# A change to a kernel

A Trainium2 kernel in raw Bass. Each change is traced through the code before it is run; then its result is given, and at the end why.

## The inputs

From the reference program:

~~~python
kernel_name = 'mk_flamingo_gated_d4_seqx_r8_4cd68b'
~~~

The reference program's inputs, by name, type and shape:

~~~text
x: float32 [16, 128, 128]
ctx_1024: float32 [16, 128, 128]
mask_1x1xSxS2_ik0: int32 [1, 1, 128, 128]
g_xattn: float32 [4]
g_ffn: float32 [4]
L0_ffn_Wr: float32 [128, 8]
L0_ffn_Wg: float32 [8, 128, 256]
L0_ffn_Wu: float32 [8, 128, 256]
L0_ffn_Wd: float32 [8, 256, 128]
L1_xattn_hW: float32 [128, 128]
L1_xattn_hb: float32 [128]
L1_xattn_cW: float32 [128, 128]
L1_xattn_cb: float32 [128]
L1_xattn_qW: float32 [128, 128]
L1_xattn_qb: float32 [128]
L1_xattn_kW: float32 [128, 128]
L1_xattn_kb: float32 [128]
L1_xattn_vW: float32 [128, 128]
L1_xattn_vb: float32 [128]
L1_xattn_oW: float32 [128, 128]
L1_xattn_ob: float32 [128]
L1_ffn_router_w: float32 [16, 128]
L1_ffn_bias: float32 [16]
L1_ffn_gate_w: float32 [16, 128, 128]
L1_ffn_up_w: float32 [16, 128, 128]
L1_ffn_down_w: float32 [16, 128, 128]
L1_ffn_sh_gate_w: float32 [128, 256]
L1_ffn_sh_up_w: float32 [128, 256]
L1_ffn_sh_down_w: float32 [256, 128]
L2_xattn_Wq: float32 [128, 128]
L2_xattn_bq: float32 [128]
L2_xattn_Wk: float32 [128, 128]
L2_xattn_bk: float32 [128]
L2_xattn_Wv: float32 [128, 128]
L2_xattn_bv: float32 [128]
L2_xattn_Wo: float32 [128, 128]
L2_xattn_bo: float32 [128]
L2_ffn_slot_init: float32 [64, 128]
L2_ffn_slot_scale: float32 [64, 1]
L2_ffn_w1: float32 [64, 256]
L2_ffn_b1: float32 [64]
L2_ffn_w2: float32 [64, 64]
L2_ffn_b2: float32 [64]
L2_ffn_gru_wih: float32 [384, 128]
L2_ffn_gru_whh: float32 [384, 128]
L2_ffn_gru_bih: float32 [384]
L2_ffn_gru_bhh: float32 [384]
L2_ffn_wv: float32 [128, 128]
L2_ffn_bv: float32 [128]
L2_ffn_wo: float32 [128, 128]
L2_ffn_bo: float32 [128]
L2_ffn_tau: float32 [1]
L3_xattn_w_q: float32 [128, 128]
L3_xattn_b_q: float32 [128]
L3_xattn_w_k: float32 [128, 128]
L3_xattn_b_k: float32 [128]
L3_xattn_w_v: float32 [128, 128]
L3_xattn_b_v: float32 [128]
L3_xattn_w_o: float32 [128, 128]
L3_xattn_b_o: float32 [128]
L3_ffn_gate_w: float32 [32, 128]
L3_ffn_gate_bias: float32 [32]
L3_ffn_w_gate: float32 [32, 64, 128]
L3_ffn_w_up: float32 [32, 64, 128]
L3_ffn_w_down: float32 [32, 128, 64]
L3_ffn_sh_gate: float32 [128, 128]
L3_ffn_sh_up: float32 [128, 128]
L3_ffn_sh_down: float32 [128, 128]
~~~

## The kernel

This version passes the check below. Parts that the changes do not touch are left out, as marked.

~~~python
from contextlib import ExitStack
import numpy as np
import concourse.bass as bass
from concourse import mybir
F32 = mybir.dt.float32
BF16 = mybir.dt.bfloat16
I32 = mybir.dt.int32
ALU = mybir.AluOpType
ACT = mybir.ActivationFunctionType
AX = mybir.AxisListType
P = 128
NB = 16
GB = 4
NG = NB // GB
TG = GB * P
PHASES = 8
LN_EPS = 1e-5
LOWEST = -3.0e38
TAKEN = 3.0e38
# ... lines 20 to 26 stand in the diff
SLOT_TOP = 8
MOE = {
    1: dict(E=8, F=256, SH=0, K=2, GK=0),
    3: dict(E=16, F=128, SH=256, K=4, GK=2),
    7: dict(E=32, F=64, SH=128, K=8, GK=4),
}
for _m in MOE.values():
    _m["NR"] = _m["E"] * _m["F"] // P
# ... lines 35 to 41 stand in the diff
    hW=(P, P), qWT=(P, P), cW=(P, P), kWT=(P, P), vWT=(P, P), oWT=(P, P),
    hb=(P, 1), qb=(P, 1), cb=(P, 1), kb=(P, 1), vb=(P, 1), ob=(P, 1),
    Wr1=(P, 8), Wr3=(P, 16), Wr7=(P, 32), rb3=(P, 16), rb7=(P, 32),
    Wq4=(P, HEAD_TILES * P), Wk4=(P, HEAD_TILES * P), Wv4=(P, P), Wo4=(P, P),
    bq4=(P, HEAD_TILES), bk4=(P, HEAD_TILES), bv4=(P, 1), bo4=(P, 1),
    Wq6=(P, HEAD_TILES * P), Wk6=(P, HEAD_TILES * P), Wv6=(P, P), Wo6=(P, P),
    bq6=(P, HEAD_TILES), bk6=(P, HEAD_TILES), bv6=(P, 1), bo6=(P, 1),
    slot_init=(SLOTS, P), slot_scale=(SLOTS, 1), w1x=(P, SLOT_HID), w1m=(P, SLOT_HID),
# ... lines 50 to 56 stand in the diff
        at[name] = (rows, n, cols)
        n += cols
    return at, n
SMALL_AT, SMALL_N = columns(SMALL)
CONST_AT, CONST_N = columns(CONST)
SEL_AT, SEL_N = {}, P
for _p, _m in MOE.items():
# ... lines 64 to 67 left out
        self.eng, self.sem, self.n = eng, sem, 0
    def add(self, instruction):
        instruction.then_inc(self.sem, 1)
        self.n += 1
        return self.n
    def settle(self, n=None):
        self.eng.wait_ge(self.sem, self.n if n is None else n)
# ... lines 75 to 79 left out
def build(nc, small_d, const_d, constb_d, x_d, ctx_d, mask_d, moe_d, out_d, phases=PHASES):
    last = NG * phases
    with ExitStack() as ctx:
        def sb(name, shape, dt=F32):
            return ctx.enter_context(nc.sbuf_tensor(name, shape, dt))
        sems = {}
        def sem(name):
            if name not in sems:
                sems[name] = ctx.enter_context(nc.semaphore(name))
            return sems[name]
        T = ctx.enter_context(nc.psum_tensor("T", [P, TG], F32))
        Y = ctx.enter_context(nc.psum_tensor("Y", [P, TG], F32))
        B = [ctx.enter_context(nc.psum_tensor(f"B{i}", [P, TG], F32)) for i in range(6)]
        X = sb("X", [P, NB * P])
        CT = sb("CT", [P, NB * P])
        small = sb("small", [P, SMALL_N])
# ... lines 96 to 103 stand in the diff
        def K(name):
            rows, at, cols = CONST_AT[name]
            return const[0:rows, at:at + cols]
        ident = K("ident")
        identb = constb[:, 0:P]
        xhat = [sb(f"xhat{i}", [P, TG]) for i in range(2)]
        xhat_t = [sb(f"xhat_t{i}", [P, TG]) for i in range(2)]
        cg = [sb(f"cg{i}", [P, TG]) for i in range(2)]
        ysb = sb("ysb", [P, TG])
        tgate = sb("tgate", [P, PHASES])
        ybias = sb("ybias", [P, PHASES])
        stats = sb("stats", [P, GB, 6])
        mv = sb("mv", [P, GB, 2])
# ... lines 117 to 123 stand in the diff
            def tile(self, shape):
# ... lines 125 to 131 stand in the diff
                    a = a.rearrange("p (a b c) -> p a b c", a=shape[1], b=shape[2])
                return a
        def token_tile(g, j):
            return X[:, bass.ds(g * TG + j * P, P)]
        def norm(dve, st, g, s):
# ... lines 137 to 145 left out
            for j in range(GB):
                ins = nc.vector.tensor_scalar(xhat[h][:, j * P:(j + 1) * P], token_tile(g, j),
                                              mv[:, j, 0:1], rstd[:, j:j + 1], ALU.subtract, ALU.mult)
            ins.then_inc(sem("xhat_ready"), 1)
        def finish_dve(dve, g, s):
            dve.wait_ge(sem("yt_ready"), s)
            nc.vector.tensor_tensor(X[:, bass.ds(g * TG, TG)], X[:, bass.ds(g * TG, TG)], T[:],
                                    ALU.add).then_inc(sem("x_updated"), 1)
            dve.wait_ge(sem("x_updated"), s)
        def finish_pe(pe, s):
            pe.wait_ge(sem("xhat_t_ready"), s + 1)
            pe.wait_ge(sem("ysb_ready"), s)
            for j in range(GB):
                ins = nc.tensor.transpose(T[:, j * P:(j + 1) * P], ysb[:, j * P:(j + 1) * P], ident)
            ins.then_inc(sem("yt_ready"), 1)
        def norm_pe(pe, s, h):
# ... lines 162 to 164 left out
            elif s == 1:
                pe.wait_ge(sem("xhat_t_ready"), s)
            for j in range(GB):
                ins = nc.tensor.transpose(T[:, j * P:(j + 1) * P], xhat[h][:, j * P:(j + 1) * P], ident)
            ins.then_inc(sem("xt_ready"), 1)
        def norm_act(act, s, h):
            act.wait_ge(sem("xt_ready"), s + 1)
            nc.scalar.copy(xhat_t[h][:], T[:]).then_inc(sem("xhat_t_ready"), 1)
        def result_act(act, p, s):
            act.wait_ge(sem("y_ready"), s + 1)
            if not isinstance(s, int) or s > 0:
                act.wait_ge(sem("yt_ready"), s)
            nc.scalar.activation(ysb[:], Y[:], ACT.Identity, bias=ybias[:, p:p + 1],
                                 scale=tgate[:, p:p + 1]).then_inc(sem("ysb_ready"), 1)
        def stages(eng, p, st=None):
            if st:
                st.restart()
            with eng.Fori(0, NG // 2) as r:
                for g, before, after, h in ((2 * r, r * -2 + 3, 2 * r + 1, 0), (2 * r + 1, 2 * r, r * -2 + 2, 1)):
                    yield g, before, after, h
                    if st:
# ... lines 186 to 194 stand in the diff
                    kt = CT[:, g * TG + j * P:g * TG + (j + 1) * P]
                    ins = nc.tensor.matmul(B[h][:, j * P:(j + 1) * P], kt, kt, start=True, stop=True)
                ins.then_inc(sem("p0_scores"), 1)
# ... lines 198 to 201 left out
                if g > 0:
                    pe.wait_ge(sem("ysb_ready"), g)
                for j in range(GB):
                    o, q = Y[:, j * P:(j + 1) * P], xhat[h][:, j * P:(j + 1) * P]
                    nc.tensor.matmul(o, q, sm[h][:, j * P:(j + 1) * P], start=True, stop=False)
                    ins = nc.tensor.matmul(o, q, ident, start=False, stop=True)
                ins.then_inc(sem("y_ready"), 1)
                norm_pe(pe, g + 1, 1 - h)
        def p0_dve(dve, st):
            for g in range(NG):
# ... lines 212 to 214 left out
                if g >= 2:
                    dve.wait_ge(sem("y_ready"), g - 1)
                nc.vector.tensor_tensor(
                    sm[h][:].rearrange("p (j t) -> p j t", j=GB),
                    B[h][:].rearrange("p (j t) -> p j t", j=GB),
# ... lines 220 to 225 stand in the diff
                result_act(act, 0, g)
                norm_act(act, g + 1, (g + 1) % 2)
        wqh = sb("wqh", [P, P])
# ... lines 229 to 243 left out
        def setup_pe(pe):
            pe.wait_ge(sem("small_loaded"), 16)
            mm = nc.tensor.matmul
            mm(B[2][:, 0:P], S("hW"), S("qWT"), start=True, stop=True)
            mm(B[2][:, P:2 * P], S("cW"), S("kWT"), start=True, stop=True)
            mm(B[2][:, 2 * P:3 * P], S("cW"), S("vWT"), start=True, stop=True)
            mm(B[2][:, 3 * P:4 * P], S("wv"), S("woT"), start=True, stop=True)
            mm(B[3][:, 0:1], S("qWT"), S("hb"), start=True, stop=True)
            mm(B[3][:, 1:2], S("kWT"), S("cb"), start=True, stop=True)
            mm(B[3][:, 2:3], S("vWT"), S("cb"), start=True, stop=True)
            mm(B[3][:, 3:4], S("Wo4"), S("bv4"), start=True, stop=True)
            mm(B[3][:, 4:5], S("woT"), S("bv5"), start=True, stop=True)
            mm(B[3][:, 5:6], S("Wo6"), S("bv6"), start=True, stop=True).then_inc(sem("setup_mm"), 1)
# ... lines 257 to 265 left out
            mm(B[4][:, P:P + 1], S("oWT"), bcols[:, 2:3], start=True, stop=True).then_inc(sem("setup_mm"), 1)
        def setup_dve(dve, st):
            st.restart()
            v = nc.vector
            dve.wait_ge(sem("small_loaded"), 16)
            st.add(v.memset(mean_w[:], 1.0 / SLOTS))
            v.tensor_scalar(slots[:], S("slot_init"), S("slot_scale"), None, ALU.mult).then_inc(sem("setup_slots"), 1)
# ... lines 273 to 275 left out
            for k, b in enumerate(("qb", "kb", "vb", "bo4", "bo5", "bo6")):
                st.add(v.tensor_tensor(bcols[:, k:k + 1], B[3][:, k:k + 1], S(b), ALU.add))
            st.add(v.tensor_tensor(brz[:], S("bih", 0, 2), S("bhh", 0, 2), ALU.add))
            st.add(v.tensor_scalar(rtau[:], S("tau"), -1.0, None, ALU.mult))
            st.settle()
            st.add(v.tensor_tensor(rtau[:], rtau[:], S("tau"), ALU.max))
# ... lines 282 to 284 left out
            st.add(v.reciprocal(rtau[:], rtau[:]))
# ... lines 286 to 291 left out
            st.add(v.tensor_tensor(b1x[:], B[5][0:SLOT_HID, 0:1], S("b1"), ALU.add))
            for c in range(2):
                st.add(v.tensor_scalar(gh_rz[:, c, :], B[5][:, SLOTS * (c + 1):SLOTS * (c + 2)],
                                       brz[:, c:c + 1], None, ALU.add))
            st.add(v.tensor_scalar(gh_n[:], B[5][:, 3 * SLOTS:4 * SLOTS], S("bhh", 2, 3), None, ALU.add))
            st.add(v.tensor_tensor(bcols[:, 6:7], B[4][:, P:P + 1], S("ob"), ALU.add))
# ... lines 298 to 303 stand in the diff
            st.settle()
            v.engine_nop().then_inc(sem("setup_done"), 1)
        area1 = Area()
        su = [area1.tile([P, TG]) for i in range(RING)]
        sh = [area1.tile([P, TG]) for i in range(2)]
        sg = [area1.tile([P, TG]) for i in range(2)]
        hh = [area1.tile([P, TG]) for i in range(3)]
        cw_t = sb("cw_t", [96, TG], BF16)
        parts = sb("parts", [P, GB, 96], BF16)
        route = {}
        for p, m in MOE.items():
            E, NGR = m["E"], m["E"] // m["EG"]
            t = dict(
                vals=sb(f"vals{p}", [P, GB, E + 8 - m["K"]]), rep=sb(f"rep{p}", [P, GB, 8]),
                work=sb(f"work{p}", [P, GB, E + 8 - m["K"]]), m8=sb(f"m8_{p}", [P, GB, 8]),
                msk=sb(f"msk{p}", [P, GB, E]), sig=sb(f"sig{p}", [P, GB, E]),
                w=sb(f"w{p}", [P, GB, E]), tot=sb(f"tot{p}", [P, GB]), rec=sb(f"rec{p}", [P, GB]),
                comb=sb(f"comb{p}", [P, GB, E]), r1=sb(f"r1_{p}", [P, GB, E]),
                parts=parts)
            t["part"] = t["parts"][:, :, 0:3 * E].rearrange("p j (a e) -> p j a e", a=3)
            if m["GK"]:
                t.update(
                    s=sb(f"s{p}", [P, GB * NGR, 4]), pair=sb(f"pair{p}", [P, GB * NGR, 6]),
                    gv=sb(f"gv{p}", [P, GB, NGR + 8 - m["GK"]]), grep=sb(f"grep{p}", [P, GB, 8]),
                    gwork=sb(f"gwork{p}", [P, GB, NGR + 8 - m["GK"]]), gm=sb(f"gm{p}", [P, GB, NGR]),
                    gz=sb(f"gz{p}", [P, GB, NGR]), ms=sb(f"ms{p}", [P, GB * NGR, 4]))
            route[p] = t
        def route_setup(st):
            st.add(nc.vector.memset(parts[:], 0.0))
            for p, m in MOE.items():
# ... lines 334 to 377 left out
        def route_top2(dve, st, p, g):
            m, t, v = MOE[p], route[p], nc.vector
            E = m["E"]
            dve.wait_ge(sem(f"logits{p}"), g + 1)
# ... lines 382 to 397 left out
        def route_groups(dve, st, p, g):
            m, t, v = MOE[p], route[p], nc.vector
            E, NGR = m["E"], m["E"] // m["EG"]
            dve.wait_ge(sem(f"sig_ready{p}"), g + 1)
# ... lines 402 to 404 left out
            at = 0
# ... lines 406 to 441 left out
        def moe_pe(pe, p):
            m = MOE[p]
            NC, NR, E = m["NC"], m["NR"], m["E"]
            wg, wu, wd = moe_w[p]
            pe.wait_ge(sem(f"moe{p}_loaded"), 48)
            pe.wait_ge(sem("constb_loaded"), 16)
            for g, _, _, h in stages(pe, p):
# ... lines 449 to 454 left out
                ins.then_inc(sem(f"logits{p}"), 1)
                for i in range(NC + TURN + 1):
                    if i < NC:
                        if i >= 2:
                            pe.wait_ge(sem(f"su_ready{p}"), g * NC + i - 1)
# ... lines 460 to 462 left out
                        nc.tensor.matmul(B[2 + i % 2][:], wu[:, w], xt[:], start=True, stop=True)\
                            .then_inc(sem(f"up_mm{p}"), 1)
                    if i == TURN - 1:
                        pe.wait_ge(sem("weights_ready"), NG * {1: 0, 3: 1, 7: 2}[p] + g + 1)
                        for j in range(GB):
                            ins = nc.tensor.transpose(
                                B[4][0:96, 0:TG // 2].bitcast(BF16)[:, j * P:(j + 1) * P],
                                route[p]["parts"][:, j, :], identb)
# ... lines 471 to 475 left out
                    c = i - TURN
                    if 0 <= c < NR:
# ... lines 478 to 481 left out
                        at = SEL_AT[p] + c * P
                        nc.tensor.matmul(B[4 + c % 2][:], constb[0:3 * E, at:at + P], cw_t[0:3 * E, :],
                                         start=True, stop=True).then_inc(sem(f"bc_mm{p}"), 1)
                    c -= 1
                    if 0 <= c < NC:
                        if c == 0:
                            pe.wait_ge(sem("ysb_ready"), s)
# ... lines 489 to 491 left out
                        else:
                            pe.wait_ge(sem(f"su_ready{p}"), g * NC + c + 1)
                            src = sh[c - NR]
                        ins = nc.tensor.matmul(Y[:], wd[:, c * P:(c + 1) * P], src[:],
                                               start=(c == 0), stop=(c == NC - 1))
                        ins.then_inc(sem(f"down_mm{p}") if c < NC - 1 else sem("y_ready"), 1)
        def moe_act(act, p):
            m = MOE[p]
# ... lines 500 to 516 stand in the diff
                    if i == TURN - 1:
                        act.wait_ge(sem(f"cw_mm{p}"), g + 1)
                        nc.scalar.copy(cw_t[0:3 * E, :], B[4][0:3 * E, 0:TG // 2].bitcast(BF16))\
# ... lines 520 to 523 left out
        def moe_dve(dve, st, p):
            m = MOE[p]
            NC, NR = m["NC"], m["NR"]
            for g, before, after, h in stages(dve, p, st):
# ... lines 528 to 534 stand in the diff
                        if i == NR:
                            dve.wait_ge(sem("y_ready"), s)
                        dst = su[i % RING] if i < NR else sh[i - NR]
                        nc.vector.tensor_tensor(dst[:], sg[i % 2][:], B[2 + i % 2][:], ALU.mult)\
# ... lines 539 to 543 left out
                    c = i - TURN
                    if 0 <= c < NR:
                        dve.wait_ge(sem(f"bc_mm{p}"), g * NR + c + 1)
                        dve.wait_ge(sem(f"su_ready{p}"), g * NC + c + 1)
                        if c < 3:
                            dve.wait_ge(sem("y_ready"), s)
                        else:
                            dve.wait_ge(sem(f"down_mm{p}"), g * (NC - 1) + c - 2)
                        nc.vector.tensor_tensor(hh[c % 3][:], su[c % RING][:], B[4 + c % 2][:], ALU.mult)\
                            .then_inc(sem(f"hh_ready{p}"), 1)
        area2 = Area()
        q2 = area2.tile([P, TG])
        k2 = area2.tile([P, TG])
        v2 = area2.tile([P, TG])
        pr2 = area2.tile([P, TG])
        pn2 = area2.tile([P, TG])
        pt2 = area2.tile([P, TG])
        aq2 = area2.tile([P, TG])
# ... lines 562 to 566 left out
        def p2_pe(pe):
            p, mm = 2, nc.tensor.matmul
            for g, _, _, h in stages(pe, p):
# ... lines 570 to 596 left out
                pe.wait_ge(sem("ysb_ready"), s)
                mm(Y[:], S("oWT"), aq2[:], start=True, stop=True).then_inc(sem("y_ready"), 1)
        def p2_act(act):
            p = 2
            for g, _, _, h in stages(act, p):
                s = NG * p + g
                act.wait_ge(sem("k_mm2"), g + 1)
                nc.scalar.activation(k2[:], B[0][:], ACT.Identity, bias=bcols[:, 1:2]).then_inc(sem("qk_ready2"), 1)
                act.wait_ge(sem("q_mm2"), g + 1)
                nc.scalar.activation(q2[:], B[2][:], ACT.Identity, bias=bcols[:, 0:1]).then_inc(sem("qk_ready2"), 1)
                act.wait_ge(sem("nb_ready2"), g + 1)
                for j in range(GB):
                    t = slice(j * P, (j + 1) * P)
                    ins = nc.scalar.activation(pr2[:, t], B[3][:, t], ACT.Exp, bias=nb2[:, j:j + 1], scale=SCALE2,
# ... lines 611 to 614 left out
                nc.scalar.copy(pt2[:], B[4][:]).then_inc(sem("pt_ready2"), 1)
                result_act(act, p, s)
        def p2_dve(dve, st):
            p, v = 2, nc.vector
            for g, before, after, h in stages(dve, p, st):
                s = NG * p + g
# ... lines 621 to 626 left out
                v.tensor_scalar(nb2[:], mx2[:], -SCALE2, None, ALU.mult).then_inc(sem("nb_ready2"), 1)
                norm(dve, st, after, (s + 1, 1 - h))
                dve.wait_ge(sem("exp_ready2"), g + 1)
                st.add(v.reciprocal(ri2[:], rs2[:]))
                st.settle()
                v.tensor_tensor(pn2[:].rearrange("p (j k) -> p j k", j=GB), pr2[:].rearrange("p (j k) -> p j k", j=GB),
                                ri2[:].unsqueeze(2).to_broadcast([P, GB, P]), ALU.mult).then_inc(sem("pn_ready2"), 1)
                dve.wait_ge(sem("av_mm2"), g + 1)
# ... lines 635 to 671 stand in the diff
                for j in range(GB):
                    ins = mm(B[4][:, j * P:(j + 1) * P], cg[h][:, j * P:(j + 1) * P], S(f"Wv{p}"),
                             start=True, stop=True)
                if p == 6:
                    rows, at, _ = SMALL_AT["Wv6"]
                    for j in range(GB):
                        ins = mm(B[5][0:HALF, j * HALF:(j + 1) * HALF], cg[h][:, j * P:(j + 1) * P:2],
                                 small[:, at + HALF:at + P], start=True, stop=True)
# ... lines 680 to 704 stand in the diff
                        norm_pe(pe, s + 1, 1 - h)
                    u = t - 2
                    if 0 <= u < NU:
                        j, a = UNITS[u]
                        w = width(p, a)
                        pe.wait_ge(sem(f"es_ready{p}"), NU * g + u + 1)
                        if u >= 2:
                            pe.wait_ge(sem(f"pt_ready{p}"), NU * g + u - 1)
                        for i in range(4 * w // P):
                            c = slice(i * P, (i + 1) * P)
                            ins = nc.tensor.transpose(B[2 + u % 2][:, c], es[u % 2][:, c], ident)
                        ins.then_inc(sem(f"pt_mm{p}"), 1)
                    u = t - 3
                    if 0 <= u < NU:
# ... lines 719 to 757 stand in the diff
                        act.wait_ge(sem(f"sd_ready{p}"), NU * g + t + 1)
                        if t >= 2:
# ... lines 760 to 766 stand in the diff
                        j, a = UNITS[u]
                        w = width(p, a)
                        act.wait_ge(sem(f"pt_mm{p}"), NU * g + u + 1)
                        if u >= 2:
                            act.wait_ge(sem(f"pv_mm{p}"), NU * g + u - 1)
                        nc.scalar.copy(pt[u % 2][:, 0:4 * w * w // P].rearrange("p (i q) -> p i q", q=w),
# ... lines 773 to 775 left out
                nc.scalar.copy(oT[:], B[3][:]).then_inc(sem(f"oT_ready{p}"), 1)
                result_act(act, p, s)
        def heads_dve(dve, st, p):
# ... lines 779 to 784 stand in the diff
                    for k in range(2):
                        ins = v.tensor_copy(
# ... lines 787 to 797 stand in the diff
                    if t >= 2:
                        dve.wait_ge(sem(f"es_ready{p}"), NU * g + t - 1)
                    v.tensor_tensor(sd[t % 2][0:w, 0:4 * w].rearrange("p (i k) -> p i k", i=4), bank,
                                    mxh[t % 2][0:w, :].unsqueeze(2).to_broadcast([w, 4, w]), ALU.subtract)\
# ... lines 802 to 831 stand in the diff
        m85 = area5.tile([P, GB, 8])
        wk5 = area5.tile([P, GB, SLOTS])
        e5 = area5.tile([P, GB, SLOTS])
# ... lines 835 to 837 left out
        at5 = area5.tile([SLOTS, TG])
# ... lines 839 to 846 left out
        sv5 = area5.tile([SLOTS, TG])
        def p5_pe(pe):
            p, mm = 5, nc.tensor.matmul
            for g, _, _, h in stages(pe, p):
                s = NG * p + g
                pe.wait_ge(sem("xhat_t_ready"), s + 1)
                mm(B[0][0:SLOT_HID, :], S("w1x"), xhat_t[h][:], start=True, stop=True).then_inc(sem("h_mm5"), 1)
                finish_pe(pe, s)
                pe.wait_ge(sem("h_ready5"), g + 1)
                for j in range(GB):
                    ins = mm(B[1][:, j * SLOTS:(j + 1) * SLOTS], h5[:, j * P:(j + 1) * P], S("w2"), start=True, stop=True)
# ... lines 858 to 870 left out
                mm(B[5][:, 0:NS], S("wih", 2 * P, 3 * P), gi5[:], start=True, stop=True).then_inc(sem("gx_mm5"), 1)
# ... lines 872 to 878 left out
                pe.wait_ge(sem("ysb_ready"), s)
# ... lines 880 to 882 left out
                ins.then_inc(sem("y_ready"), 1)
        def p5_act(act):
            p = 5
            for g, _, _, h in stages(act, p):
# ... lines 887 to 891 left out
                nc.scalar.activation(e5[:], e5[:], ACT.Exp, scale=rtau[:]).then_inc(sem("exp_ready5"), 1)
                norm_act(act, s + 1, 1 - h)
                act.wait_ge(sem("at_mm5"), g + 1)
                nc.scalar.copy(at5[:], B[0][0:SLOTS, :]).then_inc(sem("at_ready5"), 1)
                act.wait_ge(sem("rzx_ready5"), g + 1)
                nc.scalar.activation(rz5[:], rz5[:], ACT.Sigmoid).then_inc(sem("rz_ready5"), 1)
                act.wait_ge(sem("nx_ready5"), g + 1)
                nc.scalar.activation(n5[:], t5[:], ACT.Tanh, bias=S("bih", 2, 3)).then_inc(sem("n_ready5"), 1)
                act.wait_ge(sem("sv_mm5"), g + 1)
                nc.scalar.copy(sv5[:], B[1][0:SLOTS, :]).then_inc(sem("sv_ready5"), 1)
                result_act(act, p, s)
        def p5_dve(dve, st):
# ... lines 904 to 908 left out
            for g, before, after, h in stages(dve, p, st):
# ... lines 910 to 926 left out
                st.add(v.tensor_tensor(al5[:], e5[:], wk5[:], ALU.mult))
# ... lines 928 to 930 left out
                st.add(v.reciprocal(rec5[:], tot5[:]))
                st.settle()
                v.tensor_tensor(al5[:], al5[:], rec5[:].unsqueeze(2).to_broadcast([P, GB, SLOTS]), ALU.mult)\
# ... lines 934 to 938 left out
                st.add(v.reciprocal(ws5[:], ws5[:]))
                st.settle()
                v.tensor_tensor(gi5[:], B[2][:, 0:NS], ws5[:], ALU.mult).then_inc(sem("gi_ready5"), 1)
# ... lines 942 to 946 left out
                st.add(v.tensor_tensor(js(t5[:]), js(rz5[:, 0, :]), bs(gh_n[:]), ALU.mult))
# ... lines 948 to 952 left out
                st.add(v.tensor_tensor(hn5[:], hn5[:], rz5[:, 1, :], ALU.mult))
                st.settle()
                v.tensor_tensor(hn5[:], hn5[:], n5[:], ALU.add).then_inc(sem("hn_ready5"), 1)
# ... lines 956 to 978 stand in the diff
            gp = nc.gpsimd
            gp.memset(minus_half[:], -0.5).then_inc(sem("rstd_ready"), 1)
            pool.wait_ge(sem("rstd_ready"), 1)
# ... lines 982 to 984 left out
            for s in range(NG + 1):
                power(s)
            turn = 0
            for p in range(1, phases):
                context = p in (2, 4, 6)
                for g, _, _, h in stages(pool, p):
# ... lines 991 to 997 stand in the diff
        def _(act):
            act.dma_start(small[:], small_d).then_inc(sem("gates_loaded"), 16)
            act.dma_start(constb[:], constb_d).then_inc(sem("constb_loaded"), 16)
            act.wait_ge(sem("gates_loaded"), 16)
            nc.scalar.activation(tgate[:], S("gates"), ACT.Tanh).then_inc(sem("tgate_ready"), 1)
# ... lines 1003 to 1007 left out
            for p in range(1, phases):
                if p in MOE:
                    moe_act(act, p)
                elif p == 2:
                    p2_act(act)
                elif p == 5:
# ... lines 1014 to 1017 left out
        def _(pe):
            pe.wait_ge(sem("const_loaded"), 16)
# ... lines 1020 to 1024 left out
            for p in range(1, phases):
                if p in MOE:
                    moe_pe(pe, p)
                elif p == 2:
                    p2_pe(pe)
                elif p == 5:
# ... lines 1031 to 1033 left out
            finish_pe(pe, last)
        @block.vector
        def _(dve):
            st = Steps(dve, sem("dve_steps"))
# ... lines 1038 to 1052 stand in the diff
            dve.wait_ge(sem("gates_loaded"), 16)
            setup_dve(dve, st)
            for p in range(1, phases):
                dve.wait_ge(sem("y_ready"), NG * p)
                if p in MOE:
                    moe_dve(dve, st, p)
                elif p == 2:
                    p2_dve(dve, st)
                elif p == 5:
# ... lines 1062 to 1064 left out
            finish_dve(dve, NG - 1, last)
def packed(table, at, n, arrays):
    out = np.zeros((P, n), np.float32)
    for name, (rows, start, cols) in at.items():
        out[0:rows, start:start + cols] = arrays[name]
    return out
def head_tiles(w):
    lead = w.shape[:-1]
    out = np.zeros(lead + (HEAD_TILES, HEADS // HEAD_TILES, 32), w.dtype)
    src = w.reshape(lead + (HEADS // HEAD_TILES, HEAD_TILES, DK))
    for i in range(HEAD_TILES):
        out[..., i, :, 0:DK] = src[..., :, i, :]
    return out.reshape(lead + (HEAD_TILES * P,))
def constants():
    up = np.zeros((HALF, P), np.float32)
    for t in range(P):
        at = max((t + 0.5) * 0.5 - 0.5, 0.0)
# ... lines 1082 to 1088 stand in the diff
    for p, m in MOE.items():
        f = np.arange(m["NR"] * P)
        for part in range(3):
            out[part * m["E"] + f // m["F"], SEL_AT[p] + f] = 1.0
    return out.astype(dtype)
def layout(**inputs):
    A = {k: np.asarray(v) for k, v in inputs.items()}
    def col(a):
        return a.reshape(-1, 1)
    def per_partition(a):
        return np.broadcast_to(a.reshape(1, -1), (P, a.size))
    x2, f2, x4 = "L1_xattn_", "L2_ffn_", "L2_xattn_"
    x6 = "L3_xattn_"
    small = dict(
        gates=per_partition(np.stack([A["g_xattn"], A["g_ffn"]], 1)),
# ... lines 1104 to 1109 left out
        bq4=head_tiles(A[x4 + "bq"]).reshape(HEAD_TILES, P).T, bk4=head_tiles(A[x4 + "bk"]).reshape(HEAD_TILES, P).T,
        bq6=head_tiles(A[x6 + "b_q"]).reshape(HEAD_TILES, P).T, bk6=head_tiles(A[x6 + "b_k"]).reshape(HEAD_TILES, P).T,
# ... lines 1112 to 1114 left out
        w2=np.concatenate([A[f2 + "w2"].T, A[f2 + "b2"][None]], 0),
        wih=A[f2 + "gru_wih"].T, whh=A[f2 + "gru_whh"].T,
        bih=A[f2 + "gru_bih"].reshape(3, P).T, bhh=A[f2 + "gru_bhh"].reshape(3, P).T,
# ... lines 1118 to 1125 left out
    moe = {
# ... lines 1127 to 1144 left out
def describe(nc, arrays, phases=PHASES):
# ... lines 1146 to 1158 left out
~~~

## The check

Each version is built for the chip and then run in the instruction-level simulator with its race detector on. The run must end, and the outputs must be finite and agree with the reference within bounds. A version can fail by a data race, a semaphore race, a deadlock, NaN or inf, wrong values, a read of memory that it has not written, or a refusal by the build. The simulator fills memory that was never written with NaN and refuses most reads of bytes that still belong to an earlier tile. The race detector takes semaphore waits and drains, with what follows from them, as order. Queue order serves between TensorE's matmuls and transposes, except in the row-tile case below; on another engine it does not order a compute instruction's write after an earlier compute instruction's read, whatever the distance. It also counts as data races, when nothing orders them, two engines on one PSUM bank and 32-partition quadrant, reads included; two matmuls from different row tiles of one tiling mode into one bank and quadrant; and two Pool instructions in which different Q7 cores both read or both write the same 16 partitions, the cores being counted from each operand's start partition. A wait on an engine's compute instruction covers its earlier compute instructions. Most reads of SBUF or PSUM bytes last written under another tensor's name are refused, padding included.

## Change 1, to the kernel above

~~~diff
--- before.py
+++ after.py
@@ -20,7 +20,7 @@
 MASKED = -1.0e30
 HEADS, DK = 16, 8
 HEAD_TILES = 4
-VW = DK + 1
+VW = 32
 HALF = P // 2
 SLOTS = 64
 SLOT_HID = 64
@@ -35,7 +35,7 @@
     _m["NC"] = _m["NR"] + _m["SH"] // P
     _m["EG"] = 4
 SCALE_ROUTED = 2.5
-TURN = 6
+TURN = 8
 RING = TURN + 2
 SMALL = dict(
     gates=(P, PHASES),
@@ -50,7 +50,7 @@
     b1=(SLOT_HID, 1), w2=(SLOT_HID + 1, SLOTS), wih=(P, 3 * P), whh=(P, 3 * P),
     bih=(P, 3), bhh=(P, 3), wv=(P, P), woT=(P, P), bv5=(P, 1), bo5=(P, 1), tau=(P, 1),
 )
-CONST = dict(ident=(P, P), causal=(P, P), up=(HALF, P))
+CONST = dict(ident=(P, P), causal=(P, P), up=(P, 2 * P), rowmask=(P, 2))
 def columns(table):
     at, n = {}, 0
     for name, (rows, cols) in table.items():
@@ -96,8 +96,8 @@
         const = sb("const", [P, CONST_N])
         constb = sb("constb", [P, SEL_N], BF16)
         mask_i = sb("mask_i", [P, P], I32)
-        moe_w = {p: [sb(f"moe{p}_{n}", [P, m["NC"] * P]) for n in ("gate", "up", "down")]
-                 for p, m in MOE.items()}
+        moe_w = {p: [sb(f"moe{p}_{n}", [P, MOE[p]["NC"] * P]) for n in ("gate", "up", "down")] for p in (3, 7)}
+        moe_w[1] = [w[:, 0:MOE[1]["NC"] * P] for w in moe_w[7]]
         def S(name, a=0, b=None):
             rows, at, cols = SMALL_AT[name]
             return small[0:rows, at + a:at + (cols if b is None else b)]
@@ -117,7 +117,7 @@
         var = sb("var", [P, GB])
         rstd = sb("rstd", [P, GB])
         minus_half = sb("minus_half", [P, GB])
-        shared = sb("shared", [P, 19 * TG])
+        shared = sb("shared", [P, 23 * TG])
         class Area:
             def __init__(self):
                 self.at = 0
@@ -125,7 +125,7 @@
                 n = int(np.prod(shape[1:]))
                 a = shared[0:shape[0], self.at:self.at + n]
                 self.at += n
-                assert self.at <= 19 * TG
+                assert self.at <= 23 * TG
                 if len(shape) == 3:
                     a = a.rearrange("p (a b) -> p a b", a=shape[1])
                 elif len(shape) == 4:
@@ -186,9 +186,9 @@
                         st.restart()
         sm = [sb(f"sm{i}", [P, TG]) for i in range(2)]
         def p0_pe(pe):
-            pe.wait_ge(sem("ctx_loaded"), 16)
             for g in range(NG):
                 h = g % 2
+                pe.wait_ge(sem("ctx_loaded"), 16 * (g + 1))
                 if g >= 2:
                     pe.wait_ge(sem("p0_masked"), g - 1)
                 for j in range(GB):
@@ -220,6 +220,8 @@
                     K("causal").unsqueeze(1).to_broadcast([P, GB, P]), ALU.mult).then_inc(sem("p0_masked"), 1)
                 if g > 0:
                     finish_dve(dve, g - 1, g)
+                if g + 1 < NG:
+                    dve.wait_ge(sem(f"x_loaded{g + 1}"), 16)
                 norm(dve, st, (g + 1) % NG, (g + 1, 1 - h))
         def p0_act(act):
             for g in range(NG):
@@ -298,6 +300,9 @@
             st.settle()
             for p, k in ((2, 6), (4, 3), (5, 4), (6, 5)):
                 st.add(v.tensor_tensor(ybias[:, p:p + 1], bcols[:, k:k + 1], tgate[:, p:p + 1], ALU.mult))
+            for p in (4, 6):
+                for k in range(2):
+                    st.add(v.tensor_scalar(bkm[p][:, k, :], S(f"bk{p}"), K("rowmask")[:, k:k + 1], None, ALU.mult))
             st.add(v.tensor_scalar(mtmp[:], mask_i[:], 0, None, ALU.is_equal))
             st.settle()
             st.add(v.tensor_scalar(maskb[:], mtmp[:].unsqueeze(1).to_broadcast([P, GB, P]), MASKED, None, ALU.mult))
@@ -500,17 +505,17 @@
             NC, NR, E = m["NC"], m["NR"], m["E"]
             for g, _, _, h in stages(act, p):
                 s = NG * p + g
-                if m["GK"]:
-                    act.wait_ge(sem(f"logits{p}"), g + 1)
-                    nc.scalar.activation(route[p]["sig"][:], B[5][:, 0:GB * E].rearrange("p (j e) -> p j e", j=GB),
-                                         ACT.Sigmoid).then_inc(sem(f"sig_ready{p}"), 1)
                 for i in range(NC + TURN + 1):
                     if i < NC:
                         act.wait_ge(sem(f"gate_mm{p}"), g * NC + i + 1)
                         if i >= 2:
                             act.wait_ge(sem(f"su_ready{p}"), g * NC + i - 1)
                         nc.scalar.activation(sg[i % 2][:], B[i % 2][:], ACT.Silu).then_inc(sem(f"sg_ready{p}"), 1)
-                    if not m["GK"] and i == 3:
+                    if m["GK"] and i == 1:
+                        act.wait_ge(sem(f"logits{p}"), g + 1)
+                        nc.scalar.activation(route[p]["sig"][:], B[5][:, 0:GB * E].rearrange("p (j e) -> p j e", j=GB),
+                                             ACT.Sigmoid).then_inc(sem(f"sig_ready{p}"), 1)
+                    if not m["GK"] and i == 5:
                         act.wait_ge(sem("shifted"), g + 1)
                         nc.scalar.activation(route[p]["sig"][:], route[p]["r1"][:], ACT.Exp)\
                             .then_inc(sem("exp_ready"), 1)
@@ -528,7 +533,8 @@
                 s = NG * p + g
                 pieces = route_groups(dve, st, p, g) if m["GK"] else route_top2(dve, st, p, g)
                 for i in range(NC + TURN + 1):
-                    next(pieces, None)
+                    if i >= 2:
+                        next(pieces, None)
                     if i < NC:
                         dve.wait_ge(sem(f"sg_ready{p}"), g * NC + i + 1)
                         dve.wait_ge(sem(f"up_mm{p}"), g * NC + i + 1)
@@ -635,37 +641,32 @@
                 v.tensor_tensor(aq2[:], B[5][:], q2[:], ALU.add).then_inc(sem("aq_ready2"), 1)
         area4 = Area()
         qh = [area4.tile([P, TG]) for i in range(HEAD_TILES)]
-        kh = [area4.tile([P, TG]) for i in range(HEAD_TILES)]
-        vh = sb("vh", [P, GB * HEADS, VW])
-        vc = sb("vc", [P, GB * HEADS // 4, 2 * VW])
+        kh = [[area4.tile([P, TG]) for i in range(HEAD_TILES)] for v in range(2)]
         sd = [area4.tile([P, TG]) for i in range(2)]
         es = [area4.tile([P, TG]) for i in range(2)]
         pt = [area4.tile([P, TG]) for i in range(2)]
+        os = area4.tile([P, TG])
+        osb = area4.tile([P, GB, HEADS, DK])
+        oT = area4.tile([P, TG])
+        oc = area4.tile([P, 2, HEADS // 2, DK])
+        vh = sb("vh", [P, GB * HEADS, VW])
+        vc = sb("vc", [P, GB * HEADS // 4, 2 * VW])
         mxh = [sb(f"mxh{i}", [P, HEAD_TILES]) for i in range(2)]
-        osb = area4.tile([P, GB, HEADS, DK])
-        oc = area4.tile([HALF, GB * HEADS // 2, DK])
-        rden = [sb(f"rden{i}", [P, GB * HEADS // 2]) for i in range(2)]
-        oT = area4.tile([P, TG])
+        rden = sb("rden", [P, GB * HEAD_TILES])
+        bkm = {p: sb(f"bkm{p}", [P, 2, HEAD_TILES]) for p in (4, 6)}
         SCALEH = float(DK) ** -0.5
-        UNITS = [(j, a) for j in range(GB) for a in range(HEADS // HEAD_TILES)]
+        UNITS = [(j, a) for a in range(HEADS // HEAD_TILES) for j in range(GB)]
         NU = len(UNITS)
         def coarse(p, a):
             return p == 6 and a >= 2
         def width(p, a):
             return HALF if coarse(p, a) else P
-        def bank_of(a):
-            return B[a % 2]
-        def out_place(p, j, a, i):
-            if p == 4:
-                return B[4 + j // 2], (j % 2) * HEADS + 4 * a + i
-            return B[4 + a // 2], j * (HEADS // 2) + 4 * (a % 2) + i
         def heads_pe(pe, p):
             mm = nc.tensor.matmul
             base = 0 if p == 4 else NG
             for g, _, _, h in stages(pe, p):
                 s = NG * p + g
                 pe.wait_ge(sem("cg_ready"), NG * (1 if p == 4 else 2) + g + 1)
-                n = 2 * HEAD_TILES * g
                 for i in range(HEAD_TILES):
                     mm(B[i][:], S(f"Wk{p}", i * P, (i + 1) * P), cg[h][:], start=True, stop=True)\
                         .then_inc(sem(f"proj_mm{p}"), 1)
@@ -680,25 +681,28 @@
                 ins.then_inc(sem(f"v_mm{p}"), 1)
                 pe.wait_ge(sem("xhat_t_ready"), s + 1)
                 for i in range(HEAD_TILES):
-                    pe.wait_ge(sem(f"proj_ready{p}"), n + i + 1)
+                    pe.wait_ge(sem(f"proj_{'act' if i < 2 else 'dve'}{p}"), 4 * g + i % 2 + 1)
                     mm(B[i][:], S(f"Wq{p}", i * P, (i + 1) * P), xhat_t[h][:], start=True, stop=True)\
                         .then_inc(sem(f"proj_mm{p}"), 1)
                 finish_pe(pe, s)
-                pe.wait_ge(sem(f"proj_ready{p}"), n + 2 * HEAD_TILES)
+                pe.wait_ge(sem(f"proj_act{p}"), 4 * g + 4)
+                pe.wait_ge(sem(f"proj_dve{p}"), 4 * g + 4)
                 pe.wait_ge(sem(f"v_ready{p}"), g + 1)
-                for t in range(NU + 3):
+                for t in range(NU + 6):
                     if t < NU:
                         j, a = UNITS[t]
-                        w, rows = width(p, a), slice(32 * a, 32 * a + 32)
+                        w, rows = width(p, a), slice(64 * (a // 2), 64 * (a // 2) + 64)
                         if t >= 2:
                             pe.wait_ge(sem(f"sd_ready{p}"), NU * g + t - 1)
-                        bank = bank_of(a)
+                        bank = B[t % 2]
                         if p == 4:
                             mm(bank[:], identb, maskb[:].rearrange("p a k -> p (a k)"), start=True, stop=False,
                                skip_group_check=True)
+                        elif w < P:
+                            mm(bank[:, 0:2], identb, identb[:, 0:2], start=True, stop=True)
                         for i in range(HEAD_TILES):
                             cols = slice(j * P, (j + 1) * P, P // w)
-                            ins = mm(bank[0:w, i * w:(i + 1) * w], qh[i][rows, cols], kh[i][rows, cols],
+                            ins = mm(bank[0:w, i * w:(i + 1) * w], qh[i][rows, cols], kh[a % 2][i][rows, cols],
                                      start=(p == 6), stop=True, skip_group_check=(p == 4))
                         ins.then_inc(sem(f"score_mm{p}"), 1)
                     if t == 6:
@@ -719,39 +723,62 @@
                         j, a = UNITS[u]
                         w = width(p, a)
                         pe.wait_ge(sem(f"pt_ready{p}"), NU * g + u + 1)
+                        if j == 0 and a >= 2:
+                            pe.wait_ge(sem(f"os_ready{p}"), 4 * g + a - 1)
                         heads = P // w
                         for i in range(0, HEAD_TILES, heads):
-                            bank, n9 = out_place(p, j, a, i)
                             if coarse(p, a):
                                 val = vc[:, j * (HEADS // 4) + 2 * (a - 2) + i // 2, :]
                             else:
                                 val = vh[:, j * HEADS + 4 * a + i, :]
-                            ins = mm(bank[0:w, n9 * VW:(n9 + heads) * VW],
-                                     pt[u % 2][:, i // heads * w:(i // heads + 1) * w], val, start=True, stop=True)
+                            ins = mm(B[4 + a % 2][VW * i:VW * (i + heads), j * w:(j + 1) * w], val,
+                                     pt[u % 2][:, i // heads * w:(i // heads + 1) * w], start=True, stop=True)
                         ins.then_inc(sem(f"pv_mm{p}"), 1)
+                    a = t // 4 - 2
+                    if t % 4 == 0 and a >= 0:
+                        pe.wait_ge(sem(f"os_ready{p}"), 4 * g + a + 1)
+                        if a == 0:
+                            pe.wait_ge(sem("ysb_ready"), s)
+                        else:
+                            pe.wait_ge(sem(f"osb_ready{p}"), 4 * g + a)
+                        for x in range(GB * width(p, a) // P):
+                            ins = nc.tensor.transpose(Y[:, x * P:(x + 1) * P], os[:, x * P:(x + 1) * P], ident)
+                        ins.then_inc(sem(f"ob_mm{p}"), 1)
+                pe.wait_ge(sem(f"osb_ready{p}"), 4 * g + 4)
                 if p == 6:
-                    pe.wait_ge(sem("oc_ready"), g + 1)
-                    mm(B[2][:, 0:GB * HALF], K("up"), oc[:].rearrange("p n d -> p (n d)"), start=True, stop=True)\
-                        .then_inc(sem("up_mm"), 1)
-                pe.wait_ge(sem(f"osb_ready{p}"), g + 1)
+                    for y in range(2):
+                        ins = mm(B[2][:, y * P:(y + 1) * P], K("up")[:, y * P:(y + 1) * P],
+                                 oc[:].rearrange("p x n d -> p (x n d)"), start=True, stop=True)
+                    ins.then_inc(sem("up_mm"), 1)
+                    pe.wait_ge(sem("up_ready"), g + 1)
                 for j in range(GB):
                     ins = nc.tensor.transpose(B[3][:, j * P:(j + 1) * P],
                                               osb[:, j, :, :].rearrange("p n d -> p (n d)"), ident)
                 ins.then_inc(sem(f"oT_mm{p}"), 1)
                 pe.wait_ge(sem(f"oT_ready{p}"), g + 1)
-                pe.wait_ge(sem("ysb_ready"), s)
                 mm(Y[:], S(f"Wo{p}"), oT[:], start=True, stop=True).then_inc(sem("y_ready"), 1)
         def heads_act(act, p):
             for g, _, _, h in stages(act, p):
                 s = NG * p + g
                 n = 2 * HEAD_TILES * g
-                for i in range(2 * HEAD_TILES):
-                    dst, b = (kh, f"bk{p}") if i < HEAD_TILES else (qh, f"bq{p}")
+                for i in range(2):
                     act.wait_ge(sem(f"proj_mm{p}"), n + i + 1)
-                    i4 = i % HEAD_TILES
-                    nc.scalar.activation(dst[i4][:], B[i4][:], ACT.Identity, bias=S(b, i4, i4 + 1))\
-                        .then_inc(sem(f"proj_ready{p}"), 1)
-                for t in range(NU + 1):
+                    for v in range(2):
+                        ins = nc.scalar.activation(kh[v][i][:], B[i][:], ACT.Identity, scale=K("rowmask")[:, v:v + 1],
+                                                   bias=bkm[p][:, v, i:i + 1])
+                    ins.then_inc(sem(f"proj_act{p}"), 1)
+                for i in range(2):
+                    act.wait_ge(sem(f"proj_mm{p}"), n + HEAD_TILES + i + 1)
+                    nc.scalar.activation(qh[i][:], B[i][:], ACT.Identity, bias=S(f"bq{p}", i, i + 1))\
+                        .then_inc(sem(f"proj_act{p}"), 1)
+                for t in range(NU + 4):
+                    a = (t - 7) // 4
+                    if t >= 7 and (t - 7) % 4 == 0:
+                        act.wait_ge(sem(f"pv_mm{p}"), NU * g + 4 * a + 4)
+                        if a >= 1:
+                            act.wait_ge(sem(f"ob_mm{p}"), 4 * g + a)
+                        nc.scalar.copy(os[:, 0:GB * width(p, a)], B[4 + a % 2][:, 0:GB * width(p, a)])\
+                            .then_inc(sem(f"os_ready{p}"), 1)
                     if t < NU:
                         j, a = UNITS[t]
                         w = width(p, a)
@@ -760,7 +787,7 @@
                             act.wait_ge(sem(f"pt_mm{p}"), NU * g + t - 1)
                         nc.scalar.activation(es[t % 2][0:w, 0:4 * w], sd[t % 2][0:w, 0:4 * w], ACT.Exp,
                                              scale=SCALEH).then_inc(sem(f"es_ready{p}"), 1)
-                    if t == 7:
+                    if t == 8:
                         norm_act(act, s + 1, 1 - h)
                     u = t - 1
                     if 0 <= u < NU:
@@ -779,6 +806,13 @@
             v = nc.vector
             for g, before, after, h in stages(dve, p, st):
                 s = NG * p + g
+                n = 2 * HEAD_TILES * g
+                for i in range(2, HEAD_TILES):
+                    dve.wait_ge(sem(f"proj_mm{p}"), n + i + 1)
+                    for k in range(2):
+                        ins = v.tensor_scalar(kh[k][i][:], B[i][:], K("rowmask")[:, k:k + 1], bkm[p][:, k, i:i + 1],
+                                              ALU.mult, ALU.add)
+                    ins.then_inc(sem(f"proj_dve{p}"), 1)
                 dve.wait_ge(sem(f"v_mm{p}"), g + 1)
                 ins = v.tensor_copy(vh[:, :, 0:DK], B[4][:].rearrange("p (n d) -> p n d", d=DK))
                 if p == 6:
@@ -787,11 +821,29 @@
                             vc[k * HALF:(k + 1) * HALF, :, k * VW:k * VW + DK],
                             B[5][0:HALF, 0:GB * HALF].rearrange("p (n k d) -> p n k d", k=2, d=DK)[:, :, k, :])
                 ins.then_inc(sem(f"v_ready{p}"), 1)
+                for i in range(2, HEAD_TILES):
+                    dve.wait_ge(sem(f"proj_mm{p}"), n + HEAD_TILES + i + 1)
+                    v.tensor_scalar(qh[i][:], B[i][:], S(f"bq{p}", i, i + 1), None, ALU.add)\
+                        .then_inc(sem(f"proj_dve{p}"), 1)
                 finish_dve(dve, before, s)
-                for t in range(NU):
+                for t in range(NU + 6):
+                    a = (t - 9) // 4
+                    if t >= 9 and (t - 9) % 4 == 0:
+                        c = coarse(p, a)
+                        n = GB * width(p, a) // 32
+                        back = Y[:, 0:n * 32].rearrange("p (n d) -> p n d", d=32)
+                        dve.wait_ge(sem(f"ob_mm{p}"), 4 * g + a + 1)
+                        st.add(v.reciprocal(rden[:, 0:n], back[:, :, DK]))
+                        st.settle()
+                        dst = oc[:, :, 4 * (a - 2):4 * (a - 1), :] if c else osb[:, :, 4 * a:4 * a + 4, :]
+                        v.tensor_tensor(dst, back[:, :, 0:DK].rearrange("p (x i) d -> p x i d", i=HEAD_TILES),
+                                        rden[:, 0:n].rearrange("p (x i) -> p x i", i=HEAD_TILES).unsqueeze(3)
+                                        .to_broadcast([P, n // 4, 4, DK]), ALU.mult).then_inc(sem(f"osb_ready{p}"), 1)
+                    if t >= NU:
+                        continue
                     j, a = UNITS[t]
                     w = width(p, a)
-                    bank = bank_of(a)[0:w, 0:4 * w].rearrange("p (i k) -> p i k", i=4)
+                    bank = B[t % 2][0:w, 0:4 * w].rearrange("p (i k) -> p i k", i=4)
                     dve.wait_ge(sem(f"score_mm{p}"), NU * g + t + 1)
                     st.add(v.tensor_reduce(mxh[t % 2][0:w, :], bank, AX.X, ALU.max))
                     st.settle()
@@ -802,30 +854,11 @@
                         .then_inc(sem(f"sd_ready{p}"), 1)
                     if t == 5:
                         norm(dve, st, after, (s + 1, 1 - h))
-                dve.wait_ge(sem(f"pv_mm{p}"), NU * (g + 1))
-                halves = [(B[4 + k][:, 0:32 * VW].rearrange("p (n d) -> p n d", d=VW), rden[k], k) for k in range(2)]
-                outs = []
-                for acc, rd, k in halves:
-                    w = HALF if (p == 6 and k == 1) else P
-                    st.add(v.reciprocal(rd[0:w, :], acc[0:w, :, DK]))
-                st.settle()
-                for acc, rd, k in halves:
-                    w = HALF if (p == 6 and k == 1) else P
-                    r3 = rd[0:w, :].unsqueeze(2).to_broadcast([w, 32, DK])
-                    if p == 4:
-                        ins = v.tensor_tensor(osb[:, 2 * k:2 * k + 2, :, :].rearrange("p j n d -> p (j n) d"),
-                                              acc[:, :, 0:DK], r3, ALU.mult)
-                    elif k == 0:
-                        ins = v.tensor_tensor(osb[:, :, 0:8, :],
-                                              acc[:, :, 0:DK].rearrange("p (j n) d -> p j n d", j=GB),
-                                              rd[:].rearrange("p (j n) -> p j n", j=GB).unsqueeze(3)
-                                              .to_broadcast([P, GB, 8, DK]), ALU.mult)
-                    else:
-                        v.tensor_tensor(oc[:], acc[0:w, :, 0:DK], r3, ALU.mult).then_inc(sem("oc_ready"), 1)
-                        dve.wait_ge(sem("up_mm"), g + 1)
-                        ins = v.tensor_copy(osb[:, :, 8:16, :].rearrange("p j n d -> p j (n d)"),
-                                            B[2][:, 0:GB * HALF].rearrange("p (j n) -> p j n", j=GB))
-                ins.then_inc(sem(f"osb_ready{p}"), 1)
+                if p == 6:
+                    dve.wait_ge(sem("up_mm"), g + 1)
+                    v.tensor_copy(osb[:, :, 8:16, :].rearrange("p (x y) n d -> p y x (n d)", y=2),
+                                  B[2][:, 0:2 * P].rearrange("p (y x n) -> p y x n", y=2, x=2))\
+                        .then_inc(sem("up_ready"), 1)
         h5 = sb("h5", [SLOT_HID + 1, TG])
         area5 = Area()
         lg5 = area5.tile([P, GB, SLOTS])
@@ -956,23 +989,27 @@
         block = ctx.enter_context(nc.Block())
         @block.sync
         def _(sp):
-            sp.dma_start(const[:], const_d).then_inc(sem("const_loaded"), 16)
             for g in range(NG):
                 c = slice(g * TG, (g + 1) * TG)
                 sp.dma_start(X[:, c], x_d[:, c]).then_inc(sem(f"x_loaded{g}"), 16)
                 if g == 0:
-                    sp.dma_start(CT[:], ctx_d).then_inc(sem("ctx_loaded"), 16)
+                    sp.dma_start(const[:], const_d).then_inc(sem("const_loaded"), 16)
+                sp.dma_start(CT[:, c], ctx_d[:, c]).then_inc(sem("ctx_loaded"), 16)
+            sp.dma_start(mask_i[:], mask_d).then_inc(sem("small_loaded"), 16)
             for p in MOE:
+                if p == 7:
+                    if phases < PHASES:
+                        continue
+                    sp.wait_ge(sem("y_ready"), 2 * NG)
                 for k in range(3):
                     sp.dma_start(moe_w[p][k][:], moe_d[p][k]).then_inc(sem(f"moe{p}_loaded"), 16)
-            sp.dma_start(mask_i[:], mask_d).then_inc(sem("small_loaded"), 16)
             for g in range(NG):
                 sp.wait_ge(sem("x_updated"), last - NG + 1 + g)
                 c = slice(g * TG, (g + 1) * TG)
                 sp.dma_start(out_d[:, c], X[:, c]).then_inc(sem("stored"), 16)
             sp.wait_ge(sem("stored"), 16 * NG)
             if phases < PHASES:
-                for name, n in [("constb_loaded", 16)] + [(f"moe{p}_loaded", 48) for p in MOE]:
+                for name, n in [("constb_loaded", 16)] + [(f"moe{p}_loaded", 48) for p in (1, 3)]:
                     sp.wait_ge(sem(name), n)
         @block.gpsimd
         def _(pool):
@@ -991,7 +1028,7 @@
                     s = NG * p + g
                     if context:
                         pool.wait_ge(sem("y_ready"), s - 1)
-                        pool.wait_ge(sem("ctx_loaded"), 16)
+                        pool.wait_ge(sem("ctx_loaded"), 16 * NG)
                         gp.tensor_copy(cg[h][:], CT[:, bass.ds(g * TG, TG)]).then_inc(sem("cg_ready"), 1)
                     power(s + 1)
         @block.scalar
@@ -1038,15 +1075,15 @@
             nc.vector.memset(ybias[:], 0.0).then_inc(sem("bias0_ready"), 1)
             st.add(nc.vector.memset(ones5[:], 1.0))
             st.add(nc.vector.memset(h5[:], 1.0))
-            st.add(nc.vector.memset(vh[:], 1.0))
+            st.add(nc.vector.memset(vh[:], 0.0))
             st.add(nc.vector.memset(vc[:], 0.0))
             st.settle()
+            st.add(nc.vector.memset(vh[:, :, DK], 1.0))
             for k in range(2):
                 st.add(nc.vector.memset(vc[k * HALF:(k + 1) * HALF, :, k * VW + DK], 1.0))
             route_setup(st)
             dve.wait_ge(sem("const_loaded"), 16)
-            for g in range(NG):
-                dve.wait_ge(sem(f"x_loaded{g}"), 16)
+            dve.wait_ge(sem("x_loaded0"), 16)
             norm(dve, st, 0, (0, 0))
             p0_dve(dve, st)
             dve.wait_ge(sem("tgate_ready"), 1)
@@ -1082,7 +1119,12 @@
         i0 = int(at)
         up[i0, t] += 1.0 - (at - i0)
         up[min(i0 + 1, HALF - 1), t] += at - i0
-    return dict(ident=np.eye(P, dtype=np.float32), causal=np.triu(np.ones((P, P), np.float32)), up=up)
+    up2 = np.zeros((2, HALF, 2, P), np.float32)
+    up2[0, :, 0], up2[1, :, 1] = up, up
+    rowmask = np.zeros((4, 32, 2), np.float32)
+    rowmask[0::2, :, 0] = rowmask[1::2, :, 1] = 1.0
+    return dict(ident=np.eye(P, dtype=np.float32), causal=np.triu(np.ones((P, P), np.float32)),
+                up=up2.reshape(P, 2 * P), rowmask=rowmask.reshape(P, 2))
 def selectors(dtype):
     out = np.zeros((P, SEL_N), np.float32)
     out[:, 0:P] = np.eye(P)
~~~

### Trace

1. The hunks in order.
- VW 9→32; TURN 6→8, so RING 8→10.
- CONST: `up` becomes (P, 2P), `rowmask` (P, 2) is added.
- `moe_w[1]` becomes slices of the `moe7_*` tensors.
- `shared` goes 19→23 tiles.
- p0_pe waits `ctx_loaded` at `16 * (g + 1)`; p0_dve waits `x_loaded{g+1}` per group.
- Setup writes `bkm`.
- moe_act moves the sigmoid to i == 1 and exp to i == 5; moe_dve starts `pieces` at i = 2.
- Heads: `kh` doubled and masked, new unit order, banks B[t%2], PV output transposed into B[4]/B[5], `os`, Y as transpose target, `rden`, `oc`, split `proj_act`/`proj_dve`.
- Sync: CT loaded in four DMAs on `ctx_loaded`, mask earlier, phase 7 weights late. Pool waits `16 * NG`.
- `vh` memset to 0 with ones at DK; `up2` and `rowmask` built on the host.

2. Space. area1 holds su 10 + sh 2 + sg 2 + hh 3 = 17 tiles. area4 holds qh 4 + kh 8 + sd/es/pt 6 + os, osb, oT 3 + oc 0.25 = 21.25, under 23. Per partition, `shared` grows 8 KiB, `vh` about 5.8 KiB and `vc` about 2.9 KiB, while the three phase 1 weights give back 24 KiB. Total use falls.

3. Weight aliasing. NC is 16 for phase 1 and 17 for phase 7, so the slice fits, under the one name `moe7_*`. Does the phase 7 DMA overwrite weights still read? `sp.wait_ge(sem("y_ready"), 2 * NG)` waits for 8: four from phase 0, four from phase 1. The eighth sits on the last down matmul, so the earlier PE reads are covered.

4. MoE shift. PE needs `weights_ready` at i == TURN - 1 = 7. DVE pieces now run from i = 2, six of them up to i = 7, where i = 0..5 gave six. ACT's exp at i = 5 follows four pieces, as i = 3 did. The sigmoid at ACT i = 1 needs only `logits`, issued before PE's loop, and the first group piece waits for it at DVE i = 2. su slot reuse: su 10 overwrites su 0, read by hh 0 at DVE i = 8; PE's down 0 at its i = 9 needs that hh, and up_mm for i = 10 follows. `dve.wait_ge(sem(f"up_mm{p}"), g * NC + i + 1)` orders the write.

5. Head projections. K tiles go to B[0..3]; ACT takes B[0], B[1] and DVE takes B[2], B[3]. PE's Q matmul i waits `4 * g + i % 2 + 1` on the matching semaphore: 1, 2 on act, then 1, 2 on dve. Each side increments four times a group, and scores wait for 4 on both. The scalar operands are [P,1] columns. `bkm` is made after `gates_loaded` and `const_loaded` waits on DVE and settled before `setup_done`.

6. Score tiles. For a = 0..3, rows are 0-63, 0-63, 64-127, 64-127, and `kh[a % 2]` keeps the 32-row block of a. Could row tiles 0 and 64 meet in one bank? Unit 6 (a = 1) and unit 8 (a = 2) both use B[0], but unit 8 waits `sd_ready` for unit 6, which depends on its completed scores. Units 7 and 8 use different banks. The mask matmul uses the whole 128 rows, a different tiling mode.

7. PV and layout. Output partitions start at 0, 32, 64, 96 with 32 columns of `vh`, or at 0 and 64 with 64 columns of `vc`; all 128 partitions are written. `vh` columns 9..31 are zero and DK is one after `st.settle()`, so `os` reads no unwritten bytes. Coarse blocks transpose to partition (j%2)*64+q with x = j//2; `up2` picks parity y, and the final copy writes j = 2x+y. The layout agrees.

8. Head pipeline. ACT copies `os` at t = 7, 11, 15, 19; PE transposes at t = 8, 12, 16, 20; DVE divides at t = 9, 13, 17, 21. First trip: ACT t = 7 needs PV of unit 3 from PE t = 6, which needs pt unit 3 from ACT t = 4. PE t = 8 then needs `os_ready` 1; DVE t = 9 needs `ob_mm` 1. Middle: PE t = 12 needs `os_ready` 2 from ACT t = 11 and `osb_ready` 1 from DVE t = 9. Last: PE t = 20 needs ACT t = 19, whose PV is at PE t = 18. No cycle appears.

9. Reuse there. `rden` is rewritten after a DVE read, which queue order does not protect. The next reciprocal waits `ob_mm`, and that PE transpose waited `osb_ready` from the reading instruction, so the order follows. B[4] is rewritten for a = 2 after `os_ready` 1. Y is first overwritten after `ysb_ready` s, then only after `osb_ready`.

10. X loads have one semaphore per group. DVE waits `x_loaded0` before its first norm, then `x_loaded1..3` before norms of groups 1..3. Each wait is for the full 16 of a single DMA.

11. CT loads. The sync queue issues, for g = 0..3, `sp.dma_start(CT[:, c], ctx_d[:, c]).then_inc(sem("ctx_loaded"), 16)` with no wait between them. So four DMAs may be in flight on one semaphore. PE waits 16, 32, 48, 64 and then reads only CT group g. Does 16 prove that CT[:, 0:512] landed? The Trainium skill's DMA page says that each transfer's 16 comes from up to 16 engines finishing independently, that completion is not FIFO per issuing queue, and that two DMAs in flight on one semaphore can let a cumulative wait pass early. With 12 increments from the first and 4 from the second, 16 is met while group 0 is incomplete.

12. Does another wait close it? `const_loaded` at the start of PE concerns a different, earlier DMA, and the printed p0_pe reads CT straight after the `ctx_loaded` wait. The waits at 16, 32 and 48 are each ambiguous; 64 and the pool's `16 * NG` are totals and sound. The old code had one DMA and one wait of 16. The `moe*_loaded` waits of 48 and `stored` of 64 are totals too.

13. Ranking. The layouts, banks and pipelines of the heads close on their waits. The fault met first is at phase 0's start: a partial count on `ctx_loaded` that increments of different DMAs can meet. It is in the program on every schedule, although stale data would occur only on some. The same gap leaves the CT read unordered, but the ambiguous wait itself comes first. The forecast is a semaphore race on `ctx_loaded`; the remaining doubt is whether the detector treats transfers of one queue as ordered.

Verdict before the run: it fails with a semaphore race (chance of passing: 24 in 100).

### Result

The version failed with a semaphore race.

~~~text
SemaphoreRace: PE (I-1790) waits for semaphore $102 ctx_loaded >= 16, which can be met by SP (I-54) (incremented it to 16) and also by SP (I-60) (incremented it to 64): on hardware the wait may pass after either.
~~~

## Trying a fix

Steps 11 to 13 found this fault. The message's PE wait for `ctx_loaded >= 16` is the g = 0 case of `16 * (g + 1)`; SP (I-54) and SP (I-60) are two of the CT loads. Each CT load needs its own count, and the Pool must wait on every one.

~~~diff
--- before.py
+++ after.py
@@ -189,5 +189,5 @@
             for g in range(NG):
                 h = g % 2
-                pe.wait_ge(sem("ctx_loaded"), 16 * (g + 1))
+                pe.wait_ge(sem(f"ctx_loaded{g}"), 16)
                 if g >= 2:
                     pe.wait_ge(sem("p0_masked"), g - 1)
@@ -995,5 +995,5 @@
                 if g == 0:
                     sp.dma_start(const[:], const_d).then_inc(sem("const_loaded"), 16)
-                sp.dma_start(CT[:, c], ctx_d[:, c]).then_inc(sem("ctx_loaded"), 16)
+                sp.dma_start(CT[:, c], ctx_d[:, c]).then_inc(sem(f"ctx_loaded{g}"), 16)
             sp.dma_start(mask_i[:], mask_d).then_inc(sem("small_loaded"), 16)
             for p in MOE:
@@ -1029,5 +1029,6 @@
                     if context:
                         pool.wait_ge(sem("y_ready"), s - 1)
-                        pool.wait_ge(sem("ctx_loaded"), 16 * NG)
+                        for k in range(NG):
+                            pool.wait_ge(sem(f"ctx_loaded{k}"), 16)
                         gp.tensor_copy(cg[h][:], CT[:, bass.ds(g * TG, TG)]).then_inc(sem("cg_ready"), 1)
                     power(s + 1)
~~~

Each of the four semaphores receives 16 from exactly one DMA, so PE's wait proves that its CT slice landed, and the Pool's four waits cover all of CT in either loop form. Three more semaphores are needed; the printed names suggest that they fit, but left-out lines may create more. The larger doubt is a second fault in the reworked heads or MoE turns, which the early stop would have hidden. Their printed waits close. Chance of passing: 77 in 100.

The patched version passed the check.

The pass confirms that one semaphore per `CT` load removes the ambiguous wait; the patched version was not run on a chip. It cures the fault and keeps the four loads and PE's group-by-group start. The cause's "the Pool must wait on every one" is too strong: `pool.wait_ge(sem("y_ready"), s - 1)` asks for at least 7 there, and PE has by then passed all four `CT` waits. No run tested the Pool hunk alone. "Each `CT` load needs its own count" is too strong as well: PE could wait for the total of 64 on the one semaphore before its first read, at the price of the group-by-group start.

## Why change 1 failed

The deciding rule is on the Trainium skill's DMA page: a transfer's 16 increments come from engines that finish independently, so a cumulative wait over DMAs in flight on one semaphore can pass before the first has landed. Before the change, one DMA loaded `CT`, and 16 was the total.

On a chip the score matmuls could read stale `CT` columns. The page reports stale reads on trn2 from this pattern; this kernel was not run there.

The trace in hindsight. The forecast was right, and step 11 decided it. Step 12 rightly separates 16, 32 and 48 from the total 64; the message confirms the wait at 16 and does not name those at 32 and 48. Two details of step 12 are inexact: the old code waited for 16 in two places, PE and the pool, and for g >= 2 a wait on `p0_masked` stands between the `ctx_loaded` wait and the read of `CT`. Neither changes the forecast.

The doubt in step 13, "whether the detector treats transfers of one queue as ordered", is settled for this wait: both DMAs in the message are on SP, and the wait was still refused.

Step 4 rested partly on left-out lines: the bodies of the route pieces and the line that increments `weights_ready` are not printed, and its count of six is the number of `next(pieces, None)` calls up to i = 7. The patched version leaves the heads and MoE changes as they are and passed, which agrees with the outcome of steps 3 to 9.

To carry over. When one DMA is split into several on the same semaphore, check whether any wait asks for less than the total of those in flight; such a wait is ambiguous unless the increments that it does not count are ordered after the wait, or after the increments that it counts. A semaphore per transfer removes the doubt; so does a wait for the total, or issuing the next transfer only after a wait for the one before.
